# ScalarE order at the opening of the attention phase: early loading of the Exp table, and the place of the row-max copy among the first exponentials

A Trainium2 kernel in raw Bass, reviewed for correctness before it was run.

## The reference

~~~python
import numpy as np
import jax
import jax.numpy as jnp
def _softmax(x, axis=-1):
    return jax.nn.softmax(x, axis=axis)
def _gelu(x):
    return jax.nn.gelu(x, approximate=True)
def _silu(x):
    return jax.nn.silu(x)
def _sigmoid(x):
    return jax.nn.sigmoid(x)
def _layernorm(x, axis=-1, eps=1e-05):
    m = jnp.mean(x, axis=axis, keepdims=True)
    v = jnp.var(x, axis=axis, keepdims=True)
    return (x - m) / jnp.sqrt(v + eps)
def _scatter_add(tgt, idx, src, axis=0):
    return tgt.at[idx].add(src)
def _segment_sum(src, seg, n):
    return jax.ops.segment_sum(src, seg, n)
kernel_name = 'mk_macaron_d2_jaxref_r8_87f0fd'
def setup_inputs(seed: int=0):
    np.random.seed(seed)
    _w = jnp.asarray
    def _L0_attn_setup():
        import jax, jax.numpy as jnp
        import numpy as np
        import math
        D_MODEL = 128
        N_HEADS = 16
        HEAD_DIM = D_MODEL // N_HEADS
        BAND_RADIUS = 2
        BAND_VAL = 0.1
        def _band_mask(S, dtype):
            i = jnp.arange(S)
            band = (jnp.abs(i[:, None] - i[None, :]) <= BAND_RADIUS).astype(dtype) * BAND_VAL
            return band[None, None, :, :]
        key = jax.random.key(seed)
        ks = jax.random.split(key, 12)
        B, S = (4, 256)
        scale = 1.0 / math.sqrt(D_MODEL)
        inp = {'x': jax.random.normal(ks[0], (B, S, D_MODEL), dtype=jnp.float32), 'ocr_context': jax.random.normal(ks[1], (B, S, D_MODEL), dtype=jnp.float32), 'Wq': jax.random.normal(ks[2], (D_MODEL, D_MODEL), dtype=jnp.float32) * scale, 'bq': jnp.zeros((D_MODEL,), dtype=jnp.float32), 'Wk': jax.random.normal(ks[3], (D_MODEL, D_MODEL), dtype=jnp.float32) * scale, 'bk': jnp.zeros((D_MODEL,), dtype=jnp.float32), 'Wv': jax.random.normal(ks[4], (D_MODEL, D_MODEL), dtype=jnp.float32) * scale, 'bv': jnp.zeros((D_MODEL,), dtype=jnp.float32), 'Wo': jax.random.normal(ks[5], (D_MODEL, D_MODEL), dtype=jnp.float32) * scale, 'bo': jnp.zeros((D_MODEL,), dtype=jnp.float32), 'ocr_bias': jax.random.normal(ks[6], (D_MODEL,), dtype=jnp.float32)}
        return inp
    _L0_attn_in = _L0_attn_setup()
    def _L0_ffn_setup():
        import jax, jax.numpy as jnp
        import numpy as np
        D_MODEL = 128
        M = 64
        INNER = 16
        key = jax.random.key(seed)
        ks = jax.random.split(key, 9)
        def init(k, shape, fan_in):
            bound = 1.0 / np.sqrt(fan_in)
            return jax.random.uniform(k, shape, jnp.float32, -bound, bound)
        x = jax.random.normal(ks[0], (16, 512, D_MODEL), dtype=jnp.float32)
        Win = init(ks[1], (D_MODEL, M), D_MODEL)
        bin_ = init(ks[2], (M,), D_MODEL)
        W1 = init(ks[3], (M, INNER), 1)
        b1 = init(ks[4], (M, INNER), 1)
        W2 = init(ks[5], (M, INNER), INNER)
        b2 = init(ks[6], (M,), INNER)
        Wout = init(ks[7], (M, D_MODEL), M)
        bout = init(ks[8], (D_MODEL,), M)
        return {'x': x, 'Win': Win, 'bin_': bin_, 'W1': W1, 'b1': b1, 'W2': W2, 'b2': b2, 'Wout': Wout, 'bout': bout}
    _L0_ffn_in = _L0_ffn_setup()
    def _L1_attn_setup():
        import jax, jax.numpy as jnp
        import numpy as np
        from math import sqrt
        N_HEAD = 16
        W_SCALE = 0.02
        def _reference_tuple_inner(x, W_dq, W_uq, W_dkv, W_uk, W_uv, W_o):
            B, T, C = x.shape
            nh = N_HEAD
            hs = C // nh
            n_kvl = W_dkv.shape[0]
            k_eff = (W_dq.T @ W_uq.T @ W_uk).reshape(nh, hs, n_kvl)
            v_eff = jnp.transpose((W_uv.T @ W_o.T).reshape(n_kvl, nh, hs), (1, 0, 2))
            c_kv = x @ W_dkv.T
            q = x @ W_dq.T @ W_uq.T
            q = q.reshape(B, T, nh, hs)
            q_lat = jnp.einsum('bqhd,hdl->bhql', q, k_eff)
            attn = jnp.einsum('bhql,bkl->bhqk', q_lat, c_kv) / sqrt(hs)
            causal = jnp.tril(jnp.ones((T, T), dtype=bool))
            attn = jnp.where(causal[None, None], attn, -jnp.inf)
            attn = jax.nn.softmax(attn, axis=-1)
            y_lat = jnp.einsum('bhqk,bkl->bhql', attn, c_kv)
            y = jnp.einsum('bhql,hld->bqhd', y_lat, v_eff).reshape(B, T, C)
            return (y, c_kv)
        key = jax.random.key(seed)
        ks = jax.random.split(key, 7)
        B, T, C = (2, 256, 128)
        QL, KVL = (64, 64)
        return {'x': jax.random.normal(ks[0], (B, T, C), dtype=jnp.float32), 'W_dq': jax.random.normal(ks[1], (QL, C), dtype=jnp.float32) * W_SCALE, 'W_uq': jax.random.normal(ks[2], (C, QL), dtype=jnp.float32) * W_SCALE, 'W_dkv': jax.random.normal(ks[3], (KVL, C), dtype=jnp.float32) * W_SCALE, 'W_uk': jax.random.normal(ks[4], (C, KVL), dtype=jnp.float32) * W_SCALE, 'W_uv': jax.random.normal(ks[5], (C, KVL), dtype=jnp.float32) * W_SCALE, 'W_o': jax.random.normal(ks[6], (C, C), dtype=jnp.float32) * W_SCALE}
    _L1_attn_in = _L1_attn_setup()
    def _L1_ffn_setup():
        import jax, jax.numpy as jnp
        import numpy as np
        BLOCK = 16
        _GRID = jnp.array([0.0, 0.5, 1.0, 1.5, 2.0, 3.0, 4.0, 6.0], dtype=jnp.float32)
        _MID = jnp.array([0.25, 0.75, 1.25, 1.75, 2.5, 3.5, 5.0], dtype=jnp.float32)
        def fp4_quant_dequant(x):
            shape = x.shape
            xb = x.reshape(shape[:-1] + (shape[-1] // BLOCK, BLOCK))
            scale = jnp.max(jnp.abs(xb), axis=-1, keepdims=True) / 6.0
            scale = jnp.maximum(scale, jnp.float32(1e-12))
            xn = xb / scale
            idx = jnp.searchsorted(_MID, jnp.abs(xn))
            q = _GRID[idx] * jnp.sign(xn) * scale
            return q.reshape(shape)
        def fp4_linear(x, w):
            xq = fp4_quant_dequant(x)
            wq = fp4_quant_dequant(w)
            return jnp.einsum('bsk,nk->bsn', xq, wq)
        key = jax.random.key(seed)
        k1, k2, k3, k4 = jax.random.split(key, 4)
        H, I = (128, 352)
        x = jax.random.normal(k1, (4, 512, H), dtype=jnp.float32)
        w_gate = jax.random.normal(k2, (I, H), dtype=jnp.float32) * 0.02
        w_up = jax.random.normal(k3, (I, H), dtype=jnp.float32) * 0.02
        w_down = jax.random.normal(k4, (H, I), dtype=jnp.float32) * 0.02
        return {'x': x, 'w_gate': w_gate, 'w_up': w_up, 'w_down': w_down}
    _L1_ffn_in = _L1_ffn_setup()
    _d = {'L0_attn_x': _L0_attn_in['x'], 'L0_attn_ocr_context': _L0_attn_in['ocr_context'], 'L0_attn_Wq': _L0_attn_in['Wq'], 'L0_attn_bq': _L0_attn_in['bq'], 'L0_attn_Wk': _L0_attn_in['Wk'], 'L0_attn_bk': _L0_attn_in['bk'], 'L0_attn_Wv': _L0_attn_in['Wv'], 'L0_attn_bv': _L0_attn_in['bv'], 'L0_attn_Wo': _L0_attn_in['Wo'], 'L0_attn_bo': _L0_attn_in['bo'], 'L0_attn_ocr_bias': _L0_attn_in['ocr_bias'], 'L0_ffn_Win': _L0_ffn_in['Win'], 'L0_ffn_bin_': _L0_ffn_in['bin_'], 'L0_ffn_W1': _L0_ffn_in['W1'], 'L0_ffn_b1': _L0_ffn_in['b1'], 'L0_ffn_W2': _L0_ffn_in['W2'], 'L0_ffn_b2': _L0_ffn_in['b2'], 'L0_ffn_Wout': _L0_ffn_in['Wout'], 'L0_ffn_bout': _L0_ffn_in['bout'], 'L1_attn_W_dq': _L1_attn_in['W_dq'], 'L1_attn_W_uq': _L1_attn_in['W_uq'], 'L1_attn_W_dkv': _L1_attn_in['W_dkv'], 'L1_attn_W_uk': _L1_attn_in['W_uk'], 'L1_attn_W_uv': _L1_attn_in['W_uv'], 'L1_attn_W_o': _L1_attn_in['W_o'], 'L1_ffn_w_gate': _L1_ffn_in['w_gate'], 'L1_ffn_w_up': _L1_ffn_in['w_up'], 'L1_ffn_w_down': _L1_ffn_in['w_down']}
    _x0 = _d['L0_attn_x']
    _d['L0_attn_x'] = jax.random.normal(jax.random.fold_in(jax.random.key(seed), 1), (8, 256, 128), dtype=_x0.dtype)
    del _x0
    return _d
def reference(L0_attn_x, L0_attn_ocr_context, L0_attn_Wq, L0_attn_bq, L0_attn_Wk, L0_attn_bk, L0_attn_Wv, L0_attn_bv, L0_attn_Wo, L0_attn_bo, L0_attn_ocr_bias, L0_ffn_Win, L0_ffn_bin_, L0_ffn_W1, L0_ffn_b1, L0_ffn_W2, L0_ffn_b2, L0_ffn_Wout, L0_ffn_bout, L1_attn_W_dq, L1_attn_W_uq, L1_attn_W_dkv, L1_attn_W_uk, L1_attn_W_uv, L1_attn_W_o, L1_ffn_w_gate, L1_ffn_w_up, L1_ffn_w_down):
    def _L0_attn_ref(x, ocr_context, Wq, bq, Wk, bk, Wv, bv, Wo, bo, ocr_bias):
        import jax, jax.numpy as jnp
        import numpy as np
        import math
        D_MODEL = 128
        N_HEADS = 16
        HEAD_DIM = D_MODEL // N_HEADS
        BAND_RADIUS = 2
        BAND_VAL = 0.1
        def _band_mask(S, dtype):
            i = jnp.arange(S)
            band = (jnp.abs(i[:, None] - i[None, :]) <= BAND_RADIUS).astype(dtype) * BAND_VAL
            return band[None, None, :, :]
        B, S, _ = x.shape
        q = x @ Wq.T + bq + ocr_bias
        k = x @ Wk.T + bk
        v = x @ Wv.T + bv
        q = q.reshape(B, S, N_HEADS, HEAD_DIM).transpose(0, 2, 1, 3)
        k = k.reshape(B, S, N_HEADS, HEAD_DIM).transpose(0, 2, 1, 3)
        v = v.reshape(B, S, N_HEADS, HEAD_DIM).transpose(0, 2, 1, 3)
        scores = jnp.einsum('bhsd,bhtd->bhst', q, k) / math.sqrt(HEAD_DIM)
        scores = scores + _band_mask(S, scores.dtype)
        attn = jax.nn.softmax(scores, axis=-1)
        out = jnp.einsum('bhst,bhtd->bhsd', attn, v)
        out = out.transpose(0, 2, 1, 3).reshape(B, S, D_MODEL)
        return out @ Wo.T + bo
    def _L0_ffn_ref(x, Win, bin_, W1, b1, W2, b2, Wout, bout):
        import jax, jax.numpy as jnp
        import numpy as np
        D_MODEL = 128
        M = 64
        INNER = 16
        s = jnp.einsum('btd,dm->btm', x, Win) + bin_
        h = jax.nn.relu(s[..., None] * W1 + b1)
        g = jnp.einsum('btmh,mh->btm', h, W2) + b2
        out = jnp.einsum('btm,md->btd', g, Wout) + bout
        return out
    def _L1_attn_ref(x, W_dq, W_uq, W_dkv, W_uk, W_uv, W_o):
        import jax, jax.numpy as jnp
        import numpy as np
        from math import sqrt
        N_HEAD = 16
        W_SCALE = 0.02
        def _reference_tuple_inner(x, W_dq, W_uq, W_dkv, W_uk, W_uv, W_o):
            B, T, C = x.shape
            nh = N_HEAD
            hs = C // nh
            n_kvl = W_dkv.shape[0]
            k_eff = (W_dq.T @ W_uq.T @ W_uk).reshape(nh, hs, n_kvl)
            v_eff = jnp.transpose((W_uv.T @ W_o.T).reshape(n_kvl, nh, hs), (1, 0, 2))
            c_kv = x @ W_dkv.T
            q = x @ W_dq.T @ W_uq.T
            q = q.reshape(B, T, nh, hs)
            q_lat = jnp.einsum('bqhd,hdl->bhql', q, k_eff)
            attn = jnp.einsum('bhql,bkl->bhqk', q_lat, c_kv) / sqrt(hs)
            causal = jnp.tril(jnp.ones((T, T), dtype=bool))
            attn = jnp.where(causal[None, None], attn, -jnp.inf)
            attn = jax.nn.softmax(attn, axis=-1)
            y_lat = jnp.einsum('bhqk,bkl->bhql', attn, c_kv)
            y = jnp.einsum('bhql,hld->bqhd', y_lat, v_eff).reshape(B, T, C)
            return (y, c_kv)
        return _reference_tuple_inner(x, W_dq, W_uq, W_dkv, W_uk, W_uv, W_o)[0]
    def _L1_ffn_ref(x, w_gate, w_up, w_down):
        import jax, jax.numpy as jnp
        import numpy as np
        BLOCK = 16
        _GRID = jnp.array([0.0, 0.5, 1.0, 1.5, 2.0, 3.0, 4.0, 6.0], dtype=jnp.float32)
        _MID = jnp.array([0.25, 0.75, 1.25, 1.75, 2.5, 3.5, 5.0], dtype=jnp.float32)
        def fp4_quant_dequant(x):
            shape = x.shape
            xb = x.reshape(shape[:-1] + (shape[-1] // BLOCK, BLOCK))
            scale = jnp.max(jnp.abs(xb), axis=-1, keepdims=True) / 6.0
            scale = jnp.maximum(scale, jnp.float32(1e-12))
            xn = xb / scale
            idx = jnp.searchsorted(_MID, jnp.abs(xn))
            q = _GRID[idx] * jnp.sign(xn) * scale
            return q.reshape(shape)
        def fp4_linear(x, w):
            xq = fp4_quant_dequant(x)
            wq = fp4_quant_dequant(w)
            return jnp.einsum('bsk,nk->bsn', xq, wq)
        gate = fp4_linear(x, w_gate)
        y = fp4_linear(x, w_up)
        h = jax.nn.silu(gate) * y
        return fp4_linear(h, w_down)
    x = L0_attn_x
    x = x + 0.5 * _L0_ffn_ref(_layernorm(x, axis=-1), L0_ffn_Win, L0_ffn_bin_, L0_ffn_W1, L0_ffn_b1, L0_ffn_W2, L0_ffn_b2, L0_ffn_Wout, L0_ffn_bout)
    x = x + _L0_attn_ref(_layernorm(x, axis=-1), L0_attn_ocr_context, L0_attn_Wq, L0_attn_bq, L0_attn_Wk, L0_attn_bk, L0_attn_Wv, L0_attn_bv, L0_attn_Wo, L0_attn_bo, L0_attn_ocr_bias)
    x = x + 0.5 * _L0_ffn_ref(_layernorm(x, axis=-1), L0_ffn_Win, L0_ffn_bin_, L0_ffn_W1, L0_ffn_b1, L0_ffn_W2, L0_ffn_b2, L0_ffn_Wout, L0_ffn_bout)
    x = x + 0.5 * _L1_ffn_ref(_layernorm(x, axis=-1), L1_ffn_w_gate, L1_ffn_w_up, L1_ffn_w_down)
    x = x + _L1_attn_ref(_layernorm(x, axis=-1), L1_attn_W_dq, L1_attn_W_uq, L1_attn_W_dkv, L1_attn_W_uk, L1_attn_W_uv, L1_attn_W_o)
    x = x + 0.5 * _L1_ffn_ref(_layernorm(x, axis=-1), L1_ffn_w_gate, L1_ffn_w_up, L1_ffn_w_down)
    return x
_drawn_inputs = setup_inputs
def setup_inputs(seed=0):
    import zlib
    import numpy as np
    out = dict(_drawn_inputs(seed))
    spreads = {'L0_attn_bq': (0.0, 0.585),
     'L0_attn_bk': (0.0, 0.8),
     'L0_attn_bv': (0.0, 0.1),
     'L0_attn_bo': (0.0, 0.1)}
    factors = {'L0_ffn_bin_': 8.0,
     'L1_attn_W_dq': 8.0,
     'L1_attn_W_uq': 8.0,
     'L1_attn_W_dkv': 8.0,
     'L1_attn_W_uk': 8.0,
     'L1_attn_W_uv': 8.0,
     'L1_attn_W_o': 8.0,
     'L1_ffn_w_gate': 5.845,
     'L1_ffn_w_up': 5.617,
     'L1_ffn_w_down': 5.64}
    for name, (base, spread) in spreads.items():
        noise = np.random.default_rng([zlib.crc32(name.encode()), seed]).standard_normal(out[name].shape)
        drawn = base * np.exp(spread * noise) if base else spread * noise
        out[name] = jnp.asarray(drawn.astype(out[name].dtype))
    for name, factor in factors.items():
        out[name] = (out[name] * factor).astype(out[name].dtype)
    return out
~~~

## The kernel before

This version passed the check below.

Parts that the change does not touch are left out, as marked.

~~~python
import math
import numpy as np
from functools import partial
import concourse.bass as bass
from concourse import mybir
from contextlib import ExitStack
B, S, D = 8, 256, 128
P = 128
H, HD = 16, 8
NT = B * S // P
M, INNER = 64, 16
KVL, QL = 64, 64
FI = 352
BLK = 16
NPART = 3
NCYC = 2 * NPART - 1
NQK = NPART * NPART * HD
NST = NQK + NPART
EPS = 1e-5
BAND = 2
BAND_UNIT = 10.0
BAND_GAIN = math.exp(0.1)
QSCALE = BAND_UNIT / HD ** 0.5
HH = H // 2
NPAIR = INNER // 2
HA = 5
ND = INNER - 2 * HA
NEG = -1e30
ROUND = 1.5 * 2.0 ** 22
EXP_BITS = 0x7F800000
TIE_DOWN = 1.0 - 2.0 ** -22
SIX = 6.0 * (1.0 - 2.0 ** -22)
SQ_SCALE = (0.185 * 2.0 ** 22) ** 0.5
SQ_BIAS = 149.0 * 2.0 ** 15
BPAD = BLK + 1
NBX, NBH = 2 * D // BLK, 2 * FI // BLK
PACKED = [("bin2", 1), ("w1", NPAIR), ("b1", NPAIR), ("w2", NPAIR), ("b2", 1), ("win", 2 * M), ("wout", D), ("bout", D),
# ... lines 38 to 41 left out
PK_FFN = sum(w for _, w in PACKED[:10])
def build(nc, A, out_d):
    f32, bf16, i32 = mybir.dt.float32, mybir.dt.bfloat16, mybir.dt.int32
    ALU, ACT, AX = mybir.AluOpType, mybir.ActivationFunctionType, mybir.AxisListType
    ctx = ExitStack()
    sems = {}
    def sem(name):
        if name not in sems:
            sems[name] = ctx.enter_context(nc.semaphore(name))
        return sems[name]
    with ctx:
        def sb(name, shape, dt=f32):
            return ctx.enter_context(nc.sbuf_tensor(name, shape, dt))
        psum = ctx.enter_context(nc.psum_tensor("psum", [P, 8, 512], f32))
# ... lines 56 to 63 left out
        maskqk = sb("maskqk", [P, P], bf16)
        mhalf = sb("mhalf", [P, 4])
        gate = sb("gate", [P, 16])
        pk = sb("pk", [P, sum(w for _, w in PACKED)])
# ... lines 68 to 111 left out
        q_dram = nc.dram_tensor("q_dram", (2, B, NPART, HD, H, S), bf16).ap()
        k_dram = nc.dram_tensor("k_dram", (2, B, NCYC, HD, H, S), bf16).ap()
# ... lines 114 to 139 left out
        sq_bias = sb("sq_bias", [P, 1])
        table = sb("table", [P, 1])
        eps_t = sb("eps_t", [P, 2])
        band_f = xbuf["v"][:, 0:P + 2 * BAND]
# ... lines 144 to 186 left out
        def ln_pool(pool, nu, par, nt):
            pool.wait_ge(sem("ln_veps"), nu + 1)
            nc.gpsimd.tensor_tensor(rstd[par][:, 0:nt], veps[par][:, 0:nt], mhalf[:, 0:nt], ALU.pow).then_inc(sem("ln_rstd"), 1)
        def xT_pe(pe, nu, tu, par, b=0):
            pe.wait_ge(sem("ln_xn"), nu + 1)
# ... lines 192 to 218 left out
        NEARLY = 2
# ... lines 220 to 363 left out
        NSAVE = 16 * 3
        def proj_phase(inst, nu0, tu0, x_ready, entry, q_ready, k_ready, between):
# ... lines 366 to 386 left out
            def act_first(act, u, par, which, tag):
                act.wait_ge(sem(f"p_{tag}ps"), u + 1)
                if not l0:
                    for el in range(2):
                        act.wait_ge(sem(f"p_dram{u % 4}{el}"), NSAVE)
# ... lines 392 to 438 left out
            def act_body(act, k, par, there):
                if there(0):
                    xT_act(act, k + (tu0 - p0), par, "p_vps", k - 1, bx)
                second = k - 1 == p0 and not l0
                if there(1):
                    act_second(act, k - 1, 1 - par, 0, "q")
                if second:
                    act_second(act, k - 1, 1 - par, 1, "k")
                if there(1) and not l0:
                    act_v(act, k - 1)
                if there(0):
                    act_first(act, k, par, 0, "q")
                if there(1) and not second:
                    act_second(act, k - 1, 1 - par, 1, "k")
                if there(0):
# ... lines 454 to 462 left out
            def dve_body(dve, k, par, there):
                if there(1) and not there(0) and l0:
                    dve_v(dve, k - 1)
                if there(0):
# ... lines 467 to 497 left out
        PR = HH // 2
        HEAD = [2 * (t % 4) + t // 4 for t in range(HH)]
        def value_rows(t):
            return t[:].rearrange("p k (n g) (x r) -> p (k n) (g x) r", g=2, x=2)
        MASKED = (3, 4)
        GR = HH // 4
        NSTACK = 16 * 2 * NPART
        NROW = 16
        def attn_phase(inst):
# ... lines 507 to 629 left out
            def pool_mask(pool, qd, slot, p):
# ... lines 631 to 633 left out
                if l0:
# ... lines 635 to 637 left out
                    ins = nc.gpsimd.tensor_tensor(wide, wide, bandw[:].unsqueeze(1).unsqueeze(1).to_broadcast([P, 2, 2, P]), ALU.mult)
                if not l0:
                    nc.gpsimd.tensor_tensor(gate[:, PR * slot + p:PR * slot + p + 1], mhalf[:, 0:1], mhalf[:, 0:1], ALU.add)
                    diag = pexp[p].rearrange("p e (t c) -> p e t c", t=2)[:, :, :, 0:P]
                    ins = nc.gpsimd.affine_select(out=diag, in_=diag, compare_op=ALU.is_ge, fill=0.0, base=0,
                                                  pattern=[[0, 2], [0, 2], [1, P]], channel_multiplier=-1)
                ins.then_inc(sem("a_msk"), 1)
            def dve_mask(dve, p):
# ... lines 646 to 649 left out
                nc.vector.tensor_tensor(wide, wide, bandw[:].unsqueeze(1).unsqueeze(1).to_broadcast([P, 2, 2, P]),
                                        ALU.mult).then_inc(sem("a_mskd"), 1)
            def act_maxT(act, qd, slot):
                act.wait_ge(sem("a_nT"), 4 * qd + (slot + 1))
                wait(act, f"a_row{(slot - 2) % 4}", NROW * (qd + (1 if slot >= 2 else 0)))
                nc.scalar.activation(nmT[slot % 2][:], bank[3][0:NPART * HH * 2, 0:P], ACT.Copy).then_inc(sem("a_nTc"), 1)
            def act_ou(act, qd, slot):
                act.wait_ge(sem("a_pv"), GR * 4 * qd + GR * (slot + 1))
                wait(act, "a_ouT", 4 * qd + (slot - 1))
                nc.scalar.activation(ou[slot % 2][:].rearrange("p t q -> p (t q)"), bank[2][:, 0:S], ACT.Copy).then_inc(sem("a_ou"), 1)
            def act_oT(act, qd, bpar):
                act.wait_ge(sem("a_oT"), 2 * qd + (bpar + 1))
                wait(act, "a_yps", 2 * qd + bpar)
                nc.scalar.activation(oT[:].rearrange("d t q -> d (t q)"), bank[3][:, 0:2 * P], ACT.Copy).then_inc(sem("a_oTc"), 1)
            def dve_max(dve, qd, slot, p):
                if p == 0:
                    wait(dve, "a_n2", 4 * qd + (slot - 1))
                for e in range(2):
                    h = 2 * p + e
                    dve.wait_ge(sem("a_s"), HH * 4 * qd + (HH * slot + h + 1))
                    if l0:
                        nc.vector.tensor_reduce(nm[slot % 2][:, HEAD[h]], bank[e].rearrange("p (t k) -> p t k", t=2), AX.X, ALU.max,
                                                negate=True).then_inc(sem("a_max"), 1)
                    else:
                        nc.vector.tensor_reduce(nm3[slot % 2][:, HEAD[h]], bank[e][:, 0:3 * P].rearrange("p (t k) -> p t k", t=3), AX.X, ALU.max,
                                                negate=True).then_inc(sem("a_max"), 1)
            def dve_causal(dve, qd, slot):
                dve.wait_ge(sem("a_max"), HH * 4 * qd + HH * (slot + 1))
                n = nm3[slot % 2]
                nc.vector.tensor_tensor(n[:, :, 1], n[:, :, 1], n[:, :, 2], ALU.min).then_inc(sem("a_nm"), 1)
            def pool_split(pool, qd, slot):
                u = 4 * qd + slot
                if l0:
                    pool.wait_ge(sem("a_max"), HH * 4 * qd + HH * (slot + 1))
                else:
                    pool.wait_ge(sem("a_nm"), u - (4 * q0 - 1))
                g, m = nc.gpsimd, nm[slot % 2][:] if l0 else nm3[slot % 2][:, :, 0:2]
                b, r, z = nmb[slot % 2], nmr[:].rearrange("p (h t) -> p h t", t=2), zero[:].rearrange("p (h t) -> p h t", t=2)
                hi, mid, lo = (b[:, i].rearrange("p (h t) -> p h t", t=2) for i in range(NPART))
                wait(pool, "a_nT", u - 1)
                g.tensor_tensor(hi, m, z, ALU.add).then_inc(sem("a_n1"), 1)
                pool.wait_ge(sem("a_n1"), u + 1)
                g.tensor_tensor(r, m, hi, ALU.subtract).then_inc(sem("a_n2"), 1)
                pool.wait_ge(sem("a_n2"), u + 1)
                g.tensor_tensor(mid, r, z, ALU.add).then_inc(sem("a_n3"), 1)
                pool.wait_ge(sem("a_n3"), u + 1)
                g.tensor_tensor(lo, r, mid, ALU.subtract).then_inc(sem("a_n4"), 1)
            def dve_norm(dve, qd, slot):
                u = 4 * qd + slot
                dve.wait_ge(sem("a_ouT"), 4 * qd + (slot + 1))
                wait(dve, "a_o", u)
                ps = bank[3][:, 0:2 * P].rearrange("p (t h r) -> p t h r", t=2, h=HH)
                nc.vector.reciprocal(rsum[:], ps[:, :, :, HD:HD + 1]).then_inc(sem("a_rs"), 1)
                dve.wait_ge(sem("a_rs"), u + 1)
                if slot % 2 == 0:
                    if l0:
                        wait(dve, "a_oT", 2 * qd + slot // 2 - 1)
                    else:
                        wait(dve, "a_x", 2 * (qd - q0) + slot // 2 - 1)
                nc.vector.tensor_tensor(o_sb[slot // 2][:, :, heads(slot):heads(slot) + HH], ps[:, :, :, 0:HD],
                                        rsum[:].to_broadcast([P, 2, HH, HD]), ALU.mult).then_inc(sem("a_o"), 1)
            def dve_y(dve, qd, bpar):
                dve.wait_ge(sem("a_yps"), 2 * qd + (bpar + 1))
                xs = tiles(4 * (qd - q0) + 2 * bpar, 2)
                nc.vector.tensor_tensor(xs, bank[3][:, 0:2 * P].rearrange("p (t d) -> p t d", t=2), xs, ALU.add).then_inc(sem("a_y"), 1)
            def pool_x(pool, qd, bpar):
                pool.wait_ge(sem("a_o"), 4 * qd + (2 * bpar + 2))
                xs = tiles(4 * (qd - q0) + 2 * bpar, 2)
                nc.gpsimd.tensor_tensor(xs, xs, o_sb[bpar][:].rearrange("p t h d -> p t (h d)"), ALU.add).then_inc(sem("a_x"), 1)
            def neighbour(qd, slot, by):
                return (qd + (slot + by) // 4, (slot + by) % 4)
            def unit(eng, which, qd, slot, has_prev, has_prev2, has_1, has_2, has_3, extra=lambda point: None):
                extra("begin")
                prev, prev2, n1, n2, n3 = (neighbour(qd, slot, k) for k in (-1, -2, 1, 2, 3))
                done = has_prev and slot % 2 == 0
                late = l0 and has_prev2 and slot % 2 == 1
                db, yb = (prev[0], prev[1] // 2), (prev2[0], prev2[1] // 2)
                if which == "sp":
                    if has_3 and has_prev:
                        sp_stack(eng, *n3)
                    if has_1 and has_prev:
                        sp_rows(eng, *n1)
                final_band = l0 and not has_1
                if which == "pool" and not final_band:
                    pool_mask(eng, qd, slot, 0)
                    pool_mask(eng, qd, slot, 1)
                    extra("mask1")
                    if has_2 and slot % 2 == 0:
                        pool_vb(eng, n2[0], n2[1] // 2)
                    pool_mask(eng, qd, slot, 2)
                    pool_mask(eng, qd, slot, 3)
                    extra("mask3")
                    if has_2:
                        pool_split(eng, *n2)
                    if done and not l0:
                        pool_x(eng, *db)
                if which == "pe":
                    opening = int(not has_prev)
                    if has_2:
                        pe_scores(eng, *n2, 0, opening, 2)
                    if has_prev:
                        pe_shifted(eng, qd, slot, 0)
                    if late:
                        pe_y(eng, *yb)
                    if has_prev:
                        pe_shifted(eng, qd, slot, 1)
                    extra("shifted1")
                    if has_2:
                        pe_scores(eng, *n2, 1, opening, 2)
                    if has_prev:
                        pe_values(eng, *prev, 1)
                    if has_2:
                        pe_scores(eng, *n2, 2, opening, 2)
                    if has_1 and has_prev:
                        pe_maxT(eng, *n1)
                    pe_shifted(eng, qd, slot, 2)
                    pe_idle(eng, opening, 2)
                    pe_shifted(eng, qd, slot, 3)
                    if has_prev:
                        if has_1:
                            eng.wait_ge(sem("a_nTc"), 4 * n1[0] + (n1[1] + 1))
                        pe_ouT(eng, *prev)
                    if has_2:
                        pe_scores(eng, *n2, 3, opening, 2)
                    pe_values(eng, qd, slot, 0)
                    if done and l0:
                        pe_oT(eng, *db)
                if which == "act":
                    if has_prev:
                        act_exp(eng, qd, slot, 0)
                        act_exp(eng, qd, slot, 1)
                    if has_1 and not has_2 and not l0:
                        act_maxT(eng, *n1)
                    if has_prev:
                        act_ou(eng, *prev)
                    if has_1 and has_prev and (has_2 or l0):
                        act_maxT(eng, *n1)
                    extra("maxT")
                    act_exp(eng, qd, slot, 2)
                    act_exp(eng, qd, slot, 3)
                    if done and l0:
                        act_oT(eng, *db)
                if which == "dve":
                    if has_2:
                        dve_max(eng, *n2, 0)
                    if late:
                        dve_y(eng, *yb)
                    if has_2:
                        dve_max(eng, *n2, 1)
                    extra("max1")
                    if has_2:
                        dve_max(eng, *n2, 2)
                    if final_band:
                        dve_mask(eng, 0)
                        dve_mask(eng, 1)
                    if has_prev:
                        dve_norm(eng, *prev)
                    if final_band:
                        dve_mask(eng, 2)
                    if has_2:
                        dve_max(eng, *n2, 3)
                        if not l0:
                            dve_causal(eng, *n2)
                extra("end")
            def saved(sp, c, els=range(2)):
                for e in els:
                    sp.wait_ge(sem(f"p_dram{c}{e}"), NSAVE * (inst + 1))
            def prefetch(eng, which):
                if which == "sp":
                    eng.wait_ge(sem("c_const"), 16 * 3)
                    saved(eng, 0, [0])
                    sp_stack(eng, q0, 0)
                    sp_stack(eng, q0, 1)
                    saved(eng, 0, [1])
                    sp_stack(eng, q0, 2)
            def front(eng, which, slot):
                if l0 and slot == 0 and which in ("pe", "pool"):
                    eng.wait_ge(sem("c_masks"), 1)
                if l0 and slot == 0 and which == "pe":
                    eng.wait_ge(sem("c_ba"), 6)
                if slot == 0:
                    if which == "pool" or which == "pe" and l0:
                        eng.wait_ge(sem("p_v"), 4 * inst + 4)
                if slot == 1 and which == "pe":
                    if not l0:
                        eng.wait_ge(sem("p_v"), 4 * inst + 4)
                    for tag in "qk":
                        eng.wait_ge(sem(f"p_{tag}r"), 4 * inst + 4)
                if which == "pe":
                    for p in range(PR):
                        pe_scores(eng, q0, slot, p, 1)
                        if slot == 1 and p == 1:
                            pe_maxT(eng, q0, 0)
                    if slot == 1:
                        pe_shifted(eng, q0, 0, 0)
                        pe_shifted(eng, q0, 0, 1)
                        pe_maxT(eng, q0, 1)
                if which == "dve":
                    for p in range(PR):
                        dve_max(eng, q0, slot, p)
                    if not l0:
                        dve_causal(eng, q0, slot)
                if which == "sp":
                    sp_rows(eng, q0, slot)
                    if slot == 0:
                        sp_stack(eng, q0, 3)
                if which == "act":
                    if slot == 1:
                        act_exp(eng, q0, 0, 0)
                        act_exp(eng, q0, 0, 1)
                    act_maxT(eng, q0, slot)
                if which == "pool":
                    if slot == 0:
                        pool_vb(eng, q0, 0)
                    pool_split(eng, q0, slot)
            def quad(eng, which, n, beside, loop=lambda qd, slot, point: None, final=lambda slot, point: None):
                if which == "sp" and n < 2:
                    for c in ((1,), (2, 3))[n]:
                        saved(eng, c)
                if n == 0:
                    for slot in range(4):
                        unit(eng, which, q0, slot, slot > 0, slot > 1, True, True, True)
                elif n == 1:
                    if l0:
                        with eng.Fori(q0 + 1, q0 + 3) as i:
                            for slot in range(4):
                                unit(eng, which, i, slot, True, True, True, True, True)
                    else:
                        for i in range(q0 + 1, q0 + 3):
                            for slot in range(4):
                                unit(eng, which, i, slot, True, True, True, True, True, partial(loop, i, slot))
                else:
                    for slot in range(4):
                        beside(slot)
                        unit(eng, which, q0 + 3, slot, True, True, slot < 3, slot < 2, slot < 1, partial(final, slot))
            def back(eng, which, ffn=None):
                if which == "pe":
                    if ffn:
                        ffn["lead"](eng, which, "xT")
                    pe_values(eng, *last_slot, 1)
                    if ffn:
                        ffn["lead"](eng, which, "s")
                    pe_ouT(eng, *last_slot)
                if which == "act":
                    if ffn:
                        ffn["lead"](eng, which, "xT")
                    act_ou(eng, *last_slot)
                    if ffn:
                        ffn["lead"](eng, which, "s")
                if which == "dve":
                    dve_norm(eng, *last_slot)
                if l0:
                    if which == "pe":
                        pe_oT(eng, q0 + 3, 1)
                        pe_y(eng, q0 + 3, 1)
                    if which == "act":
                        act_oT(eng, q0 + 3, 1)
                        if ffn:
                            ffn["lead"](eng, which, "h")
                    if which == "dve":
                        if ffn:
                            ffn["lead"](eng, which, "next")
                        dve_y(eng, q0 + 3, 1)
                elif which == "pool":
                    pool_x(eng, q0 + 3, 1)
            return dict(prefetch=prefetch, front=front, quad=quad, back=back)
        STEPS = 8
        def quant_step(dve, n, src, width, bf, tag, count, par):
            nb = width // BLK
            def blocks(t):
                return t.rearrange("p (b k) -> p b k", k=BLK)
            am, sc, rr, rs = (bf[k][:, 0:nb] for k in ("am", f"sc{par}", "rr", "rs"))
            v, p, t = (bf[k][:, 0:width] for k in "vpt")
            if n == 1:
                wait(dve, f"{tag}s", count - 2)
            if n > 0:
                dve.wait_ge(sem(f"{tag}{n - 1}"), count)
            if n == 0:
                ins = nc.vector.tensor_reduce(am, blocks(src), AX.X, ALU.max, apply_absolute_value=True)
            elif n == 1:
                ins = nc.vector.tensor_scalar(sc, am, 1.0 / 6.0, 1e-12, ALU.mult, ALU.max)
            elif n == 2:
                ins = nc.vector.reciprocal(rr, sc)
            elif n == 3:
                ins = nc.vector.tensor_scalar(rs, rr, TIE_DOWN, None, ALU.mult)
            elif n == 4:
                return
            elif n == 5:
                ins = nc.vector.tensor_scalar(p.bitcast(i32), v.bitcast(i32), EXP_BITS, None, ALU.bitwise_and)
            elif n == 6:
                ins = nc.vector.tensor_scalar(p, p, 1.0, ROUND, ALU.max, ALU.mult)
            else:
                ins = nc.vector.tensor_tensor(t, p, v, ALU.add)
            ins.then_inc(sem(f"{tag}{n}"), 1)
        def quant_v_pool(pool, src, width, bf, tag, count):
            nb = width // BLK
            pool.wait_ge(sem(f"{tag}3"), count)
            nc.gpsimd.tensor_tensor(bf["v"][:, 0:width].rearrange("p (b k) -> p b k", k=BLK), src.rearrange("p (b k) -> p b k", k=BLK),
                                    bf["rs"][:, 0:nb].unsqueeze(2).to_broadcast([P, nb, BLK]), ALU.mult).then_inc(sem(f"{tag}4"), 1)
        def quant_pool(pool, dst, width, bf, tag, count, par, readers):
            nb = width // BLK
            p, t = (bf[k][:, 0:width] for k in "pt")
            pool.wait_ge(sem(f"{tag}7"), count)
            nc.gpsimd.tensor_tensor(t, t, p, ALU.subtract).then_inc(sem(f"{tag}8"), 1)
            pool.wait_ge(sem(f"{tag}8"), count)
            for name, v in readers:
                wait(pool, name, v)
            nc.gpsimd.tensor_tensor(dst.rearrange("p (b k) -> p b k", k=BLK), t.rearrange("p (b k) -> p b k", k=BLK),
                                    bf[f"sc{par}"][:, 0:nb].unsqueeze(2).to_broadcast([P, nb, BLK]), ALU.mult).then_inc(sem(f"{tag}s"), 1)
        KB = (P, P, FI - 2 * P)
        def fp4_phase(inst, nu0, x_ready, entry):
            d0 = 8 * inst
            def blocks(t):
                return t.rearrange("p (b k) -> p b k", k=BLK)
            def spread(t, nb):
                return t.unsqueeze(2).to_broadcast([P, nb, BLK])
            def halves(t):
                return t[:].rearrange("p (t n) -> p t n", t=2)
            late = inst == 1
            GB, UB, TB, OB = (0, 4, 3, 2) if late else (1, 3, 5, 0)
            GROUPED = 6 if late else 0
            def turn(u):
                r = u - d0
                return d0 + (r // 2 if r < GROUPED else r - GROUPED // 2)
            def norm(u):
                r = u - d0
                nu = nu0 + (turn(u) - d0 if late else r // 2)
                return nu, nu % 2, 0 if late else 2 * (r % 2)
            def pad(u, par):
                return xpad[u - d0] if late else xpad[par]
            def x_am(u, par):
                return xam_q[:, (u - d0) * NBX:(u - d0 + 1) * NBX] if late else xbuf[f"am{par}"][:]
            def x_rr(u):
                return xrr_q[:, 0:NBX] if late else xbuf["rr"][:]
            def x_rs(u):
                return xrs_q[:, (u - d0) * NBX:(u - d0 + 1) * NBX] if late else xbuf["rs"][:]
            def xq(u, par):
                return fx_q[(u - d0) % 4] if late else fx_q[par]
            ROUNDED = 3 if late else 0
            def stepped(u):
                return u - d0 >= ROUNDED
            def alone(u):
                return u - d0 >= GROUPED
            hq_flat = [hq[i][:].rearrange("p t n -> p (t n)") for i in range(2)]
            tile_blocks = NBX // 2
            def pe_x_transpose(pe, u, par):
                pe.wait_ge(sem("xo"), u + 1)
                wait(pe, "d_sg", u)
                for t in range(2):
                    last = nc.tensor.transpose(bank[GB + t][:, FI:FI + P], xq(u, par)[:, t * D:(t + 1) * D], ident[:])
                last.then_inc(sem("d_xTps"), 1)
            def pe_gate(pe, u, par):
                pe.wait_ge(sem("d_xT"), u + 1)
                for t in range(2):
                    last = nc.tensor.matmul(bank[GB + t][:, 0:FI], fxT[par][:, t * P:(t + 1) * P], wgT[:], start=True, stop=True)
                last.then_inc(sem("d_gps"), 1)
            def pe_up(pe, u, par):
                wait(pe, "d_h", u)
                for t in range(2):
                    last = nc.tensor.matmul(bank[UB + t][:, 0:FI], fxT[par][:, t * P:(t + 1) * P], wuT[:], start=True, stop=True)
                last.then_inc(sem("d_ups"), 1)
            def pe_o_transpose(pe, u, par):
                pe.wait_ge(sem("ho"), u + 1)
                for c in range(3):
                    if c == 2:
                        pe.wait_ge(sem("d_x"), u + 1)
                    for t in range(2):
                        out = bank[(TB, TB, OB)[c]][0:KB[c], (c % 2) * 2 * P + t * P:(c % 2) * 2 * P + (t + 1) * P]
                        last = nc.tensor.transpose(out, hq[par][:, t, c * P:c * P + KB[c]], ident[:])
                last.then_inc(sem("d_hTps"), 1)
            def pe_o(pe, u, par):
                pe.wait_ge(sem("d_hT"), u + 1)
                for t in range(2):
                    for c in range(3):
                        last = nc.tensor.matmul(bank[OB][:, (2 + t) * P:(3 + t) * P], hT[par][0:KB[c], c, t * P:(t + 1) * P], wdT[0:KB[c], c],
                                                start=(c == 0), stop=(c == 2))
                last.then_inc(sem("d_ops"), 1)
            def act_center(act, u, par):
                nu, lp, o = norm(u)
                act.wait_ge(sem("ln_mv"), nu + 1)
                if not late:
                    wait(act, "xv", u - 1)
                for t in range(2):
                    last = nc.scalar.activation(pad(u, par)[:, t * tile_blocks:(t + 1) * tile_blocks, 0:BLK], blocks(x[:, 2 * (u - d0) + t]),
                                                ACT.Identity, bias=mv[lp][:, o + t, 0:1], scale=-1.0)
                last.then_inc(sem("xcen"), 1)
            def act_scale(act, u, par):
                nu, lp, o = norm(u)
                act.wait_ge(sem("ln_rstd"), nu + 1)
                act.wait_ge(sem("xcen"), turn(u) + 1)
                for t in range(2):
                    xs = pad(u, par)[:, t * tile_blocks:(t + 1) * tile_blocks, 0:BLK]
                    last = nc.scalar.activation(xs, xs, ACT.Copy, scale=rstd[lp][:, o + t:o + t + 1])
                if late or o == 2:
                    last.then_inc(sem("ln_xn"), 1)
                else:
                    last.then_inc(sem("xhalf"), 1)
            def act_x_magic(act, u):
                act.wait_ge(sem("xv"), u + 1)
                wait(act, "xM", u)
                nc.scalar.activation(xbuf["S"][:], xbuf["v"][:], ACT.Square, scale=SQ_SCALE).then_inc(sem("xS"), 1)
                act.wait_ge(sem("xS"), u + 1)
                wait(act, "xq", u)
                nc.scalar.activation(xbuf["M"][:], xbuf["S"][:], ACT.Identity, bias=sq_bias[:, 0:1]).then_inc(sem("xM"), 1)
            def act_x_six(act, u):
                act.wait_ge(sem("xrr"), turn(u) + 1)
                if not late:
                    wait(act, "xv", u)
                nc.scalar.activation(x_rs(u), x_rr(u), ACT.Copy, scale=SIX).then_inc(sem("xrs"), 1)
            def act_h_square(act, u, par):
                act.wait_ge(sem("hv"), u + 1)
# ... lines 1061 to 1075 left out
            def dve_stats(dve, u, par):
                nu, lp, o = norm(u)
                if not late:
                    if o == 0:
                        ln_stats(dve, nu, lp, 2 * (u - d0), 4, x_ready(u - d0))
# ... lines 1081 to 1091 left out
            def pool_rstd(pool, u, par):
                nu, lp, o = norm(u)
                if not late:
                    if o == 0:
                        ln_pool(pool, nu, lp, 4)
# ... lines 1097 to 1233 left out
            def dve_x_scales(dve, u, par):
# ... lines 1235 to 1238 left out
                else:
                    dve.wait_ge(sem("xhalf"), (u - d0) // 2 + 1)
                if not late:
                    wait(dve, "xo", u - 1)
                nc.vector.tensor_reduce(x_am(u, par), pad(u, par)[:], AX.X, ALU.max, apply_absolute_value=True).then_inc(sem("xam"), 1)
# ... lines 1244 to 1323 left out
            def pe_body(pe, k, par, there):
                if there(5) and (k - 5 > d0 or not late):
                    pe_up(pe, k - 5, 1 - par)
                if there(4):
# ... lines 1328 to 1365 left out
            def filling(eng, which, part):
# ... lines 1367 to 1372 left out
                if at == ("act", "first"):
                    nc.scalar.activation(table[:], sq_bias[:], ACT.Silu)
                if at == ("act", "norms"):
                    act_center(eng, d0, 0)
# ... lines 1377 to 1389 left out
        NW = 3
# ... lines 1391 to 1678 left out
        NLOAD = 16 * (2 + 4)
        @block.gpsimd
        def _(pool):
# ... lines 1682 to 1684 left out
            g.affine_select(out=ident[:], in_=ident[:], compare_op=ALU.not_equal, fill=1.0, base=0,
                            pattern=[[-1, P]], channel_multiplier=1).then_inc(sem("c_id"), 1)
            g.memset(mhalf[:], -0.5).then_inc(sem("c_z"), 1)
            g.memset(wgn[:, 2], 0.0).then_inc(sem("c_wz"), 1)
            g.memset(wun[:, 2], 0.0).then_inc(sem("c_wz"), 1)
# ... lines 1690 to 1707 left out
        def _(act):
            act.wait_ge(sem("c_z"), 2)
            ones = mhalf[64:NST, 0:1].unsqueeze(2).to_broadcast([NST - 64, HH, S])
            nc.scalar.activation(kst[0][64:NST], ones, ACT.Copy, scale=-2.0).then_inc(sem("c_kst"), 1)
            act.wait_ge(sem("in_f"), 16)
# ... lines 1713 to 1743 left out
def kernel(**inputs):
# ... lines 1745 to 1750 left out
    A = {k: nc.dram_tensor(f"in_{k}", a.shape, mybir.dt.from_np(a.dtype), kind="ExternalInput").ap() for k, a in host.items()}
    out_d = nc.dram_tensor("out_x", (B, S, D), mybir.dt.float32, kind="ExternalOutput").ap()
# ... lines 1753 to 1755 left out
~~~

## The change

The opening of each attention phase should reach its steady state sooner. In the second layer, a one-column Exp into the scratch tile `table` brings in the activation table while ScalarE would otherwise wait for the first row maxima. In both layers the copy of slot 1's transposed maxima moves ahead of the second exponential of slot 0. `sp_rows` for slot 1 can then start its transfer one exponential earlier.

~~~diff
--- before.py
+++ after.py
@@ -853,12 +853,15 @@
                     sp_rows(eng, q0, slot)
                     if slot == 0:
                         sp_stack(eng, q0, 3)
                 if which == "act":
+                    if slot == 0 and not l0:
+                        nc.scalar.activation(table[:], mhalf[:, 0:1], ACT.Exp)
                     if slot == 1:
                         act_exp(eng, q0, 0, 0)
+                    act_maxT(eng, q0, slot)
+                    if slot == 1:
                         act_exp(eng, q0, 0, 1)
-                    act_maxT(eng, q0, slot)
                 if which == "pool":
                     if slot == 0:
                         pool_vb(eng, q0, 0)
                     pool_split(eng, q0, slot)
~~~

## The check

The check is the build for the chip, then a run in the instruction-level simulator with its race detector on. The run must end, and the outputs must be finite and agree with the reference within bounds. The ways it can end:

A. it passes
B. a data race: two accesses to the same memory (SBUF, PSUM or DRAM) that nothing orders, a PSUM bank conflict among them
C. a semaphore race: a wait that different increments can meet, or an increment or clear that is not ordered with a wait and can change what the wait sees
D. deadlock or hang: instructions wait on each other for ever, whether the build finds the cycle, the simulator stops, or the run times out
E. NaN or inf turns up in an output or on the way
F. wrong values: finite, but they differ from the reference by more than the check allows
G. a read of memory that was never written or still holds another tile's data, or an access out of bounds
H. the build refuses the kernel: no space, an operand or instruction that the hardware rules do not allow, or a check of the builder such as low-precision accumulation
I. the chip stops the program with an error

## The review, before the run

Only ScalarE's stream changes. It gains one instruction without a semaphore, and two existing calls swap places. The risks are a new cyclic wait, an ordering that rested on the old order, and the new instruction's operands.

**Cycle (slot 1).** ScalarE now runs exp(0,0), `act_maxT(1)`, exp(0,1).
- `act_maxT(1)` waits for `a_nT` to reach `4 * qd + 2`. TensorE's front issues `pe_shifted(eng, q0, 0, 0)`, `pe_shifted(eng, q0, 0, 1)`, then `pe_maxT(eng, q0, 1)`.
- `pe_maxT(1)` needs the Pool split of slot 1. That split waits for `a_max` at `HH*4*qd + 16` in layer 0, or for `a_nm` in layer 1. Those come from VectorE's maxima over slot 1's scores, and none of the lines shown there needs exp(0,1).
- `pool_mask` and `pe_values`, consumers of exponentials, come only after the front.
- `pe_shifted(0,1)` would block only if it had to reuse the banks of exp(0,0), and that exponential still comes first.
- In steady state `pe_maxT` also follows two shifted products and precedes the third.

The bodies of `pe_maxT`, `pe_shifted` and `act_exp` are not shown. A wait in `pe_maxT` on the second exponential would now hang. Nothing in its role calls for one: its output is bank 3, and exponentials do not use that bank as far as the lines shown go.

**Counts.** `a_nTc` still rises once per `act_maxT`, in slot order. The exponentials keep their order among themselves. No target of a wait changes.

**Lost ordering.** Formerly the second `a_nTc` implied that exp(0,1) had ended.
- Its direct user in the front is `sp_rows(q0, 1)`, which moves `nmT[1]` into slot 1's rows. Those are not the operands of slot 0's shifted products.
- Reuse of exp(0,1)'s PSUM pair by `pe_shifted(q0, 0, 3)` comes in unit 0. There `has_prev` is false, so the shown `a_nTc` wait is skipped, and protection must come from an exponential's own count. That count is untouched.

**Bank 3.** `act_maxT(1)` reads it after `pe_maxT(1)` through `a_nT`. TensorE's next shown use is `pe_maxT` for slot 2 in unit 1. Unit 0 has `has_prev` false and issues no maxT, ouT or y. Running the copy earlier only frees the bank earlier.

**nmT.** Slot 1 waits on `a_row3` for `NROW * qd`: 0 in layer 0, and every earlier transfer in layer 1. This is the same as before.

**Warm-up Exp: input.** `mhalf` is filled over all its partitions by `g.memset(mhalf[:], -0.5).then_inc(sem("c_z"), 1)`. ScalarE opens with `act.wait_ge(sem("c_z"), 2)` and already reads `mhalf` after it. No later write of `mhalf` is shown, and its other shown uses are reads.

**Warm-up Exp: output.** `table` is [P, 1], matching the input. Its only other shown use is the Silu preload on the same engine, and no shown line reads it. Write after write is the question. Between the first FP4 phase's Silu and this Exp, ScalarE waits on its own later results, such as `act.wait_ge(sem("xS"), u + 1)`. This pair is ordered.

**Tables and numerics.** Exp(-0.5) is finite. The Trainium skill's "ScalarE: Activation LUTs" says that copy and identity are present in every set and that the compiler inserts a load where a function needs one. The copies between the warm-up and the first real exponential are safe, and no computed value changes.

**Build.** The call has the form of the accepted Silu preload, with default bias and scale. It costs no new memory.

**Least trust:** the swap of `act_maxT` and exp(0,1), because the waits inside `pe_maxT` and `pe_shifted` are out of sight.

A 87%, B 4%, C 1%, D 5%, E 0.5%, F 1%, G 0.5%, H 0.5%, I 0.5%.

Forecast: A

## The result

The version passed the check.

## An earlier try

An earlier version of this change produced NaN or inf:

~~~text
NonfiniteError: dt.float32@sq_bias_set:[[1, 128], [1, 1]]_acted has 128 nonfinite elements, 100%
~~~

From that version to this one:

~~~diff
--- before.py
+++ after.py
@@ -849,19 +849,19 @@
                         dve_max(eng, q0, slot, p)
                     if not l0:
                         dve_causal(eng, q0, slot)
                 if which == "sp":
                     sp_rows(eng, q0, slot)
                     if slot == 0:
                         sp_stack(eng, q0, 3)
                 if which == "act":
                     if slot == 0 and not l0:
-                        nc.scalar.activation(table[:], sq_bias[:], ACT.Exp)
+                        nc.scalar.activation(table[:], mhalf[:, 0:1], ACT.Exp)
                     if slot == 1:
                         act_exp(eng, q0, 0, 0)
                     act_maxT(eng, q0, slot)
                     if slot == 1:
                         act_exp(eng, q0, 0, 1)
                 if which == "pool":
                     if slot == 0:
                         pool_vb(eng, q0, 0)
                     pool_split(eng, q0, slot)
~~~

## Why

The decisive evidence is the pair of runs. The earlier try differs from the passing version in one operand. With `nc.scalar.activation(table[:], sq_bias[:], ACT.Exp)` the run ended in `dt.float32@sq_bias_set:[[1, 128], [1, 1]]_acted has 128 nonfinite elements, 100%`. With `mhalf[:, 0:1]` in its place the check passes.

**The value under the warm-up Exp.** `SQ_BIAS = 149.0 * 2.0 ** 15` is 4,882,432. An fp32 exponential overflows a little above 88, so Exp of that number is inf in all 128 partitions. This matches the 128 elements and 100% of the message. The line that fills `sq_bias` is left out, so its value is inferred from the constant and from its use as bias in `act_x_magic`.

The same operand is harmless in the Silu preload, `nc.scalar.activation(table[:], sq_bias[:], ACT.Silu)`, because Silu of a large positive number is about that number. The call that failed is the preload with only the function changed. No shown line reads `table`, yet the result still counts, since the check rejects a non-finite value on the way.

`mhalf` holds -0.5 from `g.memset(mhalf[:], -0.5).then_inc(sem("c_z"), 1)`, and Exp of -0.5 is about 0.61.

**The read of `mhalf`.** ScalarE's block opens with `act.wait_ge(sem("c_z"), 2)` and reads `mhalf` right after. The warm-up runs much later in the same stream, and no later write of `mhalf` is shown. An operand that nothing had yet filled would have been a read of memory that was never written (not run).

**The swap in slot 1.** ScalarE now runs exp(0,0), the copy of slot 1's maxima, then exp(0,1). The copy waits for `a_nT` at `4 * qd + 2`.

In TensorE's front, `pe_maxT(eng, q0, 1)` follows the scores of slot 1 and `pe_shifted(eng, q0, 0, 1)`. The Pool split in front of it needs the maxima of slot 1. No shown line of these steps needs exp(0,1). Had TensorE's front put a step that needs exp(0,1) before `pe_maxT(eng, q0, 1)`, ScalarE would wait in the copy for `a_nT`, while TensorE, held at that earlier step, waited for the exponential behind the copy (not run).

**Counts and buffers.** `a_nTc` still rises once per copy and in slot order, and the exponentials keep their order, so no wait target moves. `nmT[1]` is guarded by the same `a_row3` wait as before. After `pe_maxT(1)`, the next shown write of bank 3 is the `pe_maxT` for slot 2, in the second unit, so an earlier copy only frees the bank sooner.

**Open.** The bodies of `pe_scores`, `pe_maxT`, `pe_shifted` and `act_exp` are left out. That they hold no opposing wait rests on the passing run. No timing is shown, so whether either move gains time is not settled.

## On a chip

The simulator pass does not show when the Exp table is really loaded, nor what the move is worth in time. The skill page "ScalarE: Activation LUTs" says that the compiler normally puts a load before a function that needs one and that a missing function gives wrong values without a fault; for this kernel on a chip nothing is shown.

## The review in hindsight

The forecast was right. Two steps carried it. The first was following the operand to its fill and concluding "Exp(-0.5) is finite", which is exactly the point where the earlier try failed. The second was placing `pe_shifted(eng, q0, 0, 1)` and `pe_maxT(eng, q0, 1)` against ScalarE's new order and finding no shown need for exp(0,1).

The "Build" step, "The call has the form of the accepted Silu preload", is right about what the build accepts and claims no more. That likeness covers shape and arguments only. The earlier try had the same form and the preload's own operand, and it failed on the value. The review did check the value separately, so the conclusion stood. The line `SQ_BIAS = 149.0 * 2.0 ** 15` would have shown why the choice of operand mattered.

## What to carry to other kernels

A throwaway activation that only warms up a table still computes a value, and a check for non-finite values sees it even if nothing reads the result. When such a call is copied with another function, put the operand's actual number through the new function: a constant that is harmless under Silu can overflow under Exp. When two instructions of one engine swap places, list what the producer of the earlier one's wait needs, and make sure that the delayed instruction is not among it.
